# A change to a kernel

A Trainium2 kernel in raw Bass. Each change is traced through the code before it is run; then its result is given, and at the end why.

## The inputs

From the reference program:

~~~python
kernel_name = 'mk_gnn_preln_d2_gnn_r8_4f386d'
_drawn_inputs = setup_inputs
def setup_inputs(seed: int=0):
    np.random.seed(seed)
    _w = jnp.asarray
    def _rec_inputs():
        import jax
        import jax.numpy as jnp
        _gk = jax.random.key(seed)
        x = -0.0005121 + 1.001 * jax.random.normal(jax.random.fold_in(_gk, 1), (12500, 32), jnp.float32)
        src = jax.random.randint(jax.random.fold_in(_gk, 2), (400000,), 0, 12500, jnp.int32)
        dst = jax.random.randint(jax.random.fold_in(_gk, 3), (400000,), 0, 12500, jnp.int32)
        _o = jnp.argsort(dst, stable=True)
        src = src[_o]
        dst = dst[_o]
        edge_attr_32 = -9.77346e-05 + 0.999888 * jax.random.normal(jax.random.fold_in(_gk, 12), (400000, 32), jnp.float32)
        node_vec1 = jax.random.uniform(jax.random.fold_in(_gk, 13), (12500, 1), jnp.float32, 0.0, 0.999991)
        node_vec1_n2 = jax.random.uniform(jax.random.fold_in(_gk, 14), (12500, 1), jnp.float32, 0.0, 0.999991)
        return (x, src, dst, edge_attr_32, node_vec1, node_vec1_n2)
    x, src, dst, edge_attr_32, node_vec1, node_vec1_n2 = _rec_inputs()
    def _L0_gnn_setup():
        import jax, jax.numpy as jnp
        import numpy as np
        N_NODES = 12500
        N_EDGES = 200000
        D_FEAT = 32
        key = jax.random.key(seed)
        k1, k2, k3, k4, k5 = jax.random.split(key, 5)
        src_feats = jax.random.normal(k1, (N_NODES, D_FEAT), dtype=jnp.float32)
        cj = jax.random.uniform(k2, (N_NODES, 1), dtype=jnp.float32)
        ci = jax.random.uniform(k3, (N_NODES, 1), dtype=jnp.float32)
        src_idx = jax.random.randint(k4, (N_EDGES,), 0, N_NODES, dtype=jnp.int32)
        dst_idx = jax.random.randint(k5, (N_EDGES,), 0, N_NODES, dtype=jnp.int32)
        return {'src_feats': src_feats, 'cj': cj, 'ci': ci, 'src_idx': src_idx, 'dst_idx': dst_idx}
    _L0_gnn_all = _L0_gnn_setup()
    _L0_gnn_in = {k: v for k, v in _L0_gnn_all.items() if k in ()}
    del _L0_gnn_all
    def _L1_gnn_setup():
        import jax, jax.numpy as jnp
        import numpy as np
        N_NODES = 6250
        N_EDGES = 200000
        D_FEAT = 32
        key = jax.random.key(seed)
        k1, k2, k3, k4 = jax.random.split(key, 4)
        node_feat = jax.random.normal(k1, (N_NODES, D_FEAT), dtype=jnp.float32)
        edge_feat = jax.random.normal(k2, (N_EDGES, D_FEAT), dtype=jnp.float32)
        eps = jnp.zeros((1,), dtype=jnp.float32)
        src = jax.random.randint(k3, (N_EDGES,), 0, N_NODES, dtype=jnp.int64)
        dst = jax.random.randint(k4, (N_EDGES,), 0, N_NODES, dtype=jnp.int64)
        return {'node_feat': node_feat, 'edge_feat': edge_feat, 'eps': eps, 'src': src, 'dst': dst}
    _L1_gnn_all = _L1_gnn_setup()
    _L1_gnn_in = {k: v for k, v in _L1_gnn_all.items() if k in ('eps',)}
    del _L1_gnn_all
    return {'x': x, 'src': src, 'dst': dst, 'edge_attr_32': edge_attr_32, 'node_vec1': node_vec1, 'node_vec1_n2': node_vec1_n2, 'L1_gnn_eps': _L1_gnn_in['eps']}
def setup_inputs(seed=0):
    import zlib
    import numpy as np
    out = dict(_drawn_inputs(seed))
    spreads = {}
    factors = {}
    for name, (base, spread) in spreads.items():
        noise = np.random.default_rng([zlib.crc32(name.encode()), seed]).standard_normal(out[name].shape)
        drawn = base * np.exp(spread * noise) if base else spread * noise
        out[name] = jnp.asarray(drawn.astype(out[name].dtype))
    for name, factor in factors.items():
        out[name] = (out[name] * factor).astype(out[name].dtype)
    return out
~~~

## The kernel

This version passes the check below. Parts that the changes do not touch are left out, as marked.

~~~python
import concourse.bass as bass
from concourse import mybir
from contextlib import ExitStack
F32 = mybir.dt.float32
I32 = mybir.dt.int32
F16 = mybir.dt.float16
BF16 = mybir.dt.bfloat16
ALU = mybir.AluOpType
ACT = mybir.ActivationFunctionType
AX = mybir.AxisListType.X
LN_EPS = 1e-5
def gnn_two_layers(nc, x, src, dst, edge_attr, node_vec1, node_vec1_n2, eps, out):
    N, F = x.shape
    E = src.shape[0]
    P = 128
    J = 25
    UNITS = E // (P * J)
    SORTED = 3
    PLAIN = 2
    PER = SORTED + PLAIN
    BATCHES = UNITS // PER
# ... lines 22 to 25 left out
    NP = 125
    C = N // NP
    CHUNKS = 4
    CC = C // CHUNKS
    assert N == NP * C and C == CHUNKS * CC
    BUCKETS = C // 2
    TILES = 2 * BUCKETS
    CAP = 2 * P
    SLOTS = TILES * P
    GROUP = 10
    HALF = GROUP // 2
    GROUPS = TILES // GROUP
    assert TILES == GROUPS * GROUP and GROUPS % 2 == 0 and GROUP % 2 == 0
    S = 3
    WIDE = S * F
    WS = 128
    WA = 320
    WT = 224
    UP = WA - WT
    Q = P // F
    QN = (P // Q) * C
# ... lines 47 to 61 left out
    SIDE = 19
    HIGH, LOW = 0, 1
    DIRECTS = 2 * SIDE
    PJ = PLAIN * J
    MID = PJ - DIRECTS
    SUB = 5
    CUTS = (0, 5, 10, 15, 19)
    SIDE_STEPS = len(CUTS) - 1
    SUBS = 2 * SIDE_STEPS
# ... lines 71 to 102 left out
    x_v = x.rearrange("(p c) f -> p c f", c=C)
    out_v = out.rearrange("(p c) f -> p c f", c=C)
    cj_v = node_vec1.rearrange("(p c) o -> p (c o)", c=C)
    ci_v = node_vec1_n2.rearrange("(p c) o -> p (c o)", c=C)
    table0 = nc.dram_tensor("table0", (N, WIDE), BF16, kind="Internal").ap()
# ... lines 108 to 113 stand in the diff
    words = nc.dram_tensor("words", (BATCHES + SPARE, P * PJ), F32, kind="Internal").ap()
    ordered = nc.dram_tensor("ordered", (BATCHES + SPARE, P * PJ), F32, kind="Internal").ap()
# ... lines 116 to 119 left out
    records_b = records[0:BATCHES * SLOTS, :].rearrange("(b p t) w -> b p (t w)", p=P, t=TILES)
    ctx = ExitStack()
    with ctx:
        def sb(name, shape, dt=F32):
            return ctx.enter_context(nc.sbuf_tensor(name, shape, dt))
        def pb(name, shape, dt=F32):
            return ctx.enter_context(nc.psum_tensor(name, shape, dt))
        def sem(name):
            return ctx.enter_context(nc.semaphore(name))
        ident = sb("ident", [P, P])
        ident16 = sb("ident16", [P, P], F16)
        before = sb("before", [P, P], F16)
# ... lines 132 to 139 left out
        row_key = sb("row_key", [NP, 2])
# ... lines 141 to 154 left out
        centered_room = sb("centered", [P, C * F])
# ... lines 156 to 199 left out
        attr = room[:, PLAIN * J * F:2 * PLAIN * J * F].rearrange("p (k j f) -> p k j f", k=PLAIN, j=J)
# ... lines 201 to 203 left out
        record16 = record[:].rearrange("p h t w -> p (h t w)").bitcast(F16).rearrange("p (h t w) -> p h t w", h=2, t=TILES)
# ... lines 205 to 207 left out
        message = sb("message", [P, PLAIN, J, WIDE], BF16)
        GE = GROUP * P
        SIZES = [2 * 2 * GE, 2 * GROUP * WA, MESSAGES * GROUP * WIDE, 2 * GE]
        arena = sb("arena", [P, sum(SIZES)], BF16)
        starts = [sum(SIZES[0:k]) for k in range(len(SIZES))]
        src_onehot = arena[0:NP, 0:SIZES[0]].rearrange("p (k o e) -> p k o e", k=2, o=2)
# ... lines 214 to 218 left out
        key_row = arena[0:NP, starts[3]:starts[3] + SIZES[3]].bitcast(F16).rearrange("p (k e) -> p k e", k=2)
        PIECE = CC * F
        pieces = arena[:, 0:2 * 11 * PIECE].bitcast(F32).rearrange("p (k c f) -> p k c f", c=CC, f=F)
        assert sum(SIZES) >= 2 * 11 * PIECE
        nodes = [pieces[:, k, :, :] for k in range(CHUNKS)]
        product = [pieces[0:NP, k, :, :] for k in range(CHUNKS)]
        squares = [pieces[0:NP, CHUNKS + k, :, :] for k in range(CHUNKS)]
# ... lines 226 to 231 stand in the diff
        row_room = row_order[:].rearrange("p b e -> p (b e)")
        set_left = row_room[:, 0:WIDTH]
# ... lines 234 to 273 left out
        BANK = 512
        key_rows = [pb(f"key_rows{k}", [P, 2 * BANK], F16) for k in range(2)]
# ... lines 276 to 307 left out
        record_loaded = per_layer_half("record_loaded")
        plain_loaded = per_half("plain_loaded")
# ... lines 310 to 316 stand in the diff
        pool_steps = sem("pool_steps")
        ident_ready = sem("ident_ready")
# ... lines 319 to 344 left out
        parts_ready = sem("parts_ready")
        nodes_ready = sem("nodes_ready")
        result_ready = sem("result_ready")
# ... lines 348 to 353 stand in the diff
        dst_onehot_ready = per_layer("dst_onehot_ready")
        dst_paused = per_layer("dst_paused")
# ... lines 356 to 375 left out
        direct_copied_keys = sem("direct_copied_keys")
# ... lines 377 to 394 left out
        far_gathered = per_layer("far_gathered")
# ... lines 396 to 403 stand in the diff
        far_agg = per_layer("far_agg")
# ... lines 405 to 426 left out
        def is_first(b):
            return isinstance(b, int) and b == 0
# ... lines 429 to 450 left out
        def after(b, h, u):
            return b + 1, 1 - h, u + h
        def at_least(eng, semaphore, value):
            if not isinstance(value, int) or value > 0:
                eng.wait_ge(semaphore, value)
# ... lines 456 to 482 left out
        def _(sp):
            def sp_at_least(semaphore, value):
                if not isinstance(value, int) or value > 0:
                    sp.wait_ge(semaphore, value)
                    sp.sem_inc(loads_begun, 1)
            def load_src_sorted(b, h):
                sp.dma_start(src_sorted[:, h, :].rearrange("p (v j) -> p v j", j=J),
                             src_b[bass.ds(b, 1), :, 0:SORTED, :].rearrange("o p v j -> (o p) v j")).then_inc(src_sorted_loaded[h], 16)
            def load_stage(b, h):
                for v in range(SORTED):
                    sp.dma_start(stage[:, h, v * J:(v + 1) * J, 0:F],
                                 attr_b[bass.ds(b, 1), :, v, :, :].rearrange("o p j f -> (o p) j f")).then_inc(stage_loaded[h], 16)
            def fill(b, h):
                sp.dma_start(records_b[bass.ds(b, 1), :, :].rearrange("o p (k n) -> (o p) k n", k=TILES // PAD),
                             pad[:].rearrange("p t w -> p (t w)").unsqueeze(1).to_broadcast([P, TILES // PAD, PAD * ROW])).then_inc(padded[h], 16)
            def load_record(l, b, h):
                sp.dma_start(record[:, h, :, :].rearrange("p t w -> p (t w)"),
                             records_b[bass.ds(b, 1), :, :].rearrange("o p n -> (o p) n")).then_inc(record_loaded[l][h], 16)
            load_src_sorted(0, 0)
            sp.dma_start(dst_first[:], dst.rearrange("(s n) -> s n", n=P * J)[:, 0:2]).then_inc(first_loaded, 16)
            sp.dma_start(dst_all[:, 0:PER, :], dst_pv[:, 0:PER, :]).then_inc(dst0_loaded, 16)
# ... lines 504 to 506 left out
            for k in range(CHUNKS):
                sp.dma_start(xs[:, chunk(k), :], x_v[:, chunk(k), :]).then_inc(x_loaded[k], 16)
            sp.dma_start(cj[:], cj_v).then_inc(small_loaded, 16)
            sp.dma_start(ci[:], ci_v).then_inc(small_loaded, 16)
            sp.dma_start(eps_in[:], eps.partition_broadcast(NP)).then_inc(small_loaded, 16)
            sp.dma_start(dst_all[:, PER:UNITS, :], dst_pv[:, PER:UNITS, :]).then_inc(dst_loaded, 16)
# ... lines 513 to 515 left out
            sp.dma_start(src_plain[:, 0, :].rearrange("p (v j) -> p v j", j=J),
                         src_b[BATCHES - 1, :, SORTED:PER, :]).then_inc(direct_loaded, 16)
# ... lines 518 to 520 left out
            def load_set(nth):
                sp.wait_ge(words_out, 16 * (nth + 2))
                sp.sem_inc(loads_begun, 1)
                sp.dma_start(set_left, words_rows[bass.ds(nth * P, P), :]).then_inc(set_loaded, 16)
            def step0(b, h, u, q, i):
                left = left_after(b)
                if left >= 2:
                    sp_at_least(scans_ready, b + 1)
                    load_src_sorted(b + 2, h)
# ... lines 530 to 541 stand in the diff
                    load_set(q + 2)
                if sorts_ahead(b) and i == 0:
                    sp.wait_ge(set_steps, SET_STEPS * (q + 2))
                    sp.sem_inc(loads_begun, 1)
                    sp.dma_start(ordered_rows[bass.ds((q + 1) * P, P), :], set_left).then_inc(words_out, 16)
                    sp.wait_ge(words_out, 16 * (q + 4))
                    sp.sem_inc(loads_begun, 1)
                    sp.dma_start(row_words, ordered_v[:, bass.ds((q + 1) * SET, SET), :]).then_inc(words_loaded, 16)
            over_fours(sp, step0)
            def load_far(l, s):
                sp.dma_start(src_plain[:, 0, 0:J], src_v[bass.ds(s, 1), :, :].rearrange("o p j -> (o p) j")).then_inc(far_loaded[l], 16)
                sp.dma_start(dst_far[:], dst_v[bass.ds(s, 1), :, :].rearrange("o p j -> (o p) j")).then_inc(far_loaded[l], 16)
                if l == 1:
                    sp.dma_start(attr[:, 0, :, :].rearrange("p j f -> p (j f)"),
                                 attr_v[bass.ds(s, 1), :, :].rearrange("o p n -> (o p) n")).then_inc(far_loaded[l], 16)
# ... lines 557 to 562 left out
            for k in range(PLAIN):
                sp_at_least(gathered[0][k], gathered_by(0, BATCHES - 1, k))
            far_loads(0)
            sp_at_least(wide_picked, DIRECTS * (BATCHES - 1))
            for k in range(CHUNKS):
                sp.dma_start(xs[:, chunk(k), :], x_v[:, chunk(k), :]).then_inc(x_loaded[k], 16)
            def load_plain(b, k):
# ... lines 570 to 576 stand in the diff
                load_plain(0, k)
            load_record(1, 1, 1)
            def step1(b, h, u):
                left = left_after(b)
                if left >= 1:
                    for k in range(PLAIN):
                        sp_at_least(plain_message, 2 * b + k + 1)
# ... lines 584 to 592 left out
            for k in range(CHUNKS):
                sp_at_least(result_ready, k + 1)
                sp.dma_start(out_v[NP // 2:NP, chunk(k), :], xs[NP // 2:NP, chunk(k), :]).then_inc(out_stored, 16)
            sp.wait_ge(out_stored, 32 * CHUNKS)
        @block.gpsimd
        def _(pool):
# ... lines 599 to 629 left out
                pool.memset(least_word[:, q:q + 1], float(groups.start * GROUP_WORDS)).then_inc(bounds_ready, 1)
                pool.memset(beyond_word[:, q:q + 1], float(groups.stop * GROUP_WORDS)).then_inc(bounds_ready, 1)
# ... lines 632 to 644 stand in the diff
                        bass.IndirectOffsetOnAxis(ap=indices[:, j:j + 1], axis=0)).then_inc(landed, 16)
            def scatter(b, h, u):
                at_least(pool, ranked, b)
                pool.wait_ge(stage_loaded[h], 16 * SORTED * u)
                pool.wait_ge(padded[h], 16 * u)
                pool.sem_inc(scatters_begun, 1)
# ... lines 651 to 656 left out
            def step0(b, h, u):
# ... lines 658 to 662 left out
                if is_last(b):
# ... lines 664 to 666 left out
                    pool.wait_ge(direct_done, DIRECTS * b)
# ... lines 668 to 675 left out
            with pool.If(any_beyond(pool) > 0):
                pool.wait_ge(plain_done[0], BATCHES + 1)
# ... lines 678 to 698 left out
        def _(act):
# ... lines 700 to 711 left out
            def table_part1(l, k):
                act.wait_ge(table_ready, l * CHUNKS + k + 1)
                nc.scalar.activation(parts[:, chunk(k), 0:F], centered[:, chunk(k), :], ACT.Copy).then_inc(part1_ready, 1)
            def store_table(l, k):
                if l == 0:
                    act.wait_ge(parts_ready, k + 1)
# ... lines 718 to 721 left out
            def clear_acc(l):
# ... lines 723 to 726 left out
                nc.scalar.activation(acc[:], zero[:, 0:1].to_broadcast([P, ACC]), ACT.Copy).then_inc(acc_zeroed, 1)
            for l in range(LAYERS):
# ... lines 729 to 741 left out
                def copy_keys(b, h, u, g):
                    nth = GROUPS * b + g
                    for k in range(2):
                        act.wait_ge(key_rows_ready[l], 2 * nth + k + 1)
                        if k == 0:
# ... lines 747 to 752 stand in the diff
                    for k in range(2):
                        act.wait_ge(candidates_ready[l], 2 * nth + k + 1)
                        nc.scalar.activation(
                            sorted_message[:, (2 * h + g) % MESSAGES, k * HALF:(k + 1) * HALF, :],
                            candidates[k][:, 0:HALF * WIDE].rearrange("p (t w) -> p t w", t=HALF), ACT.Copy).then_inc(message_ready[l], 1)
# ... lines 758 to 764 left out
                def second_part(b, h, u, g):
                    act.wait_ge(left_ready, GROUPS * b + g + 1)
                    nc.scalar.activation(sorted_message[:, (2 * h + g) % MESSAGES, :, F:2 * F], summed[:, (2 * h + g) % MESSAGES, :, :],
                                         ACT.Copy).then_inc(second_ready, 1)
                def copy_plain(b, k):
# ... lines 770 to 775 left out
                    nc.scalar.activation(plain_sums[:, k, :], plain_agg[k], ACT.Copy).then_inc(plain_copied[l], 1)
                def copy_pair(b):
                    act.wait_ge(direct_done, DIRECTS * (b + 1))
                    at_least(act, plain_joined_ready[0], b)
                    nc.scalar.activation(pair_sums, pair_agg, ACT.Copy).then_inc(plain_copied[0], 1)
                def copy_sorted(b, h):
                    act.wait_ge(sorted_done[l], GROUPS * (b + 1))
                    at_least(act, sorted_joined_ready[l], b)
                    nc.scalar.activation(sorted_sums[:], sorted_agg[h][0:WIDE, 0:WA], ACT.Copy).then_inc(sorted_copied[l], 1)
# ... lines 785 to 790 left out
                act.wait_ge(parts_ready, (l + 1) * CHUNKS)
                if l == 0:
                    act.wait_ge(direct_keyed, 1)
                    act.dma_start(words_v[:, 0:BATCHES, :], row_order[:]).then_inc(words_out, 16)
                    act.dma_start(words_v[:, BATCHES:BATCHES + SPARE, :], row_order[:, 0:SPARE, :]).then_inc(words_out, 16)
# ... lines 796 to 801 left out
                def copy_direct_keys(b, s):
                    act.wait_ge(direct_turned, SUBS * b + s + 1)
                    at_least(act, wide_ready, PAIRS * b + PAIRS_BY[max(s - 1, 0)])
                    n = len(STEPS[s][1]) * P
                    nc.scalar.activation(direct_row[:, s % 2, 0:n], key_rows[s % 2][0:NP, 0:n], ACT.Copy).then_inc(direct_copied_keys, 1)
# ... lines 807 to 813 left out
                def mid_onehots(b, q):
                    some = slice(q * MID // 4, (q + 1) * MID // 4)
                    act.wait_ge(mid_distances_ready, MID // 2 * b + -(-(q + 1) * MID // 8))
# ... lines 817 to 828 left out
                def copy_wide(b, h, n):
                    side, r = TILE_OF[n]
                    act.wait_ge(wide_picked, DIRECTS * b + n + 1)
                    at_least(act, direct_done, DIRECTS * b + n - 3)
                    for m in range(MEMBERS):
                        last = nc.scalar.activation(direct_message[n % DB][:, m * WIDE:(m + 1) * WIDE], candidates[n % 2][:, m * WIDE:(m + 1) * WIDE],
                                                    ACT.Copy, scale=member_is[:, h, side, r if side == HIGH else SIDE - 1 - r, m:m + 1])
# ... lines 836 to 847 stand in the diff
                            copy_direct_keys(b, g - 7)
                        if g + 2 < GROUPS:
# ... lines 850 to 854 left out
                    if not is_last(b):
                        act.wait_ge(rows_sorted, b + 1)
                        for n in range(DIRECTS):
                            s, i = STEP_OF[n]
                            if i == 0 and s + 2 < SUBS:
                                copy_direct_keys(b, s + 2)
                            copy_wide(b, h, n)
                            if n < MID // 2:
# ... lines 863 to 870 stand in the diff
                    else:
                        copy_candidates(*after(b, h, u), 0)
# ... lines 873 to 883 left out
                def window_onehots(b, k):
                    act.wait_ge(distances_ready, (GROUPS - 2) * BATCHES + 2 * b + k + 1)
                    nc.scalar.activation(plain_onehot[:, k, :, :], plain_onehot[:, k, :, :], ACT.Relu,
                                         bias=one[:, 0:1], scale=-1.0).then_inc(plain_onehot_ready[1], 1)
                def step1(b, h, u):
                    def plain_first_part(k):
                        act.wait_ge(plain_sum_ready, 2 * b + k + 1)
                        at_least(act, plain_done[1], 2 * b - 1 + k if not is_first(b) else 0)
                        nc.scalar.activation(message[:, k, :, 0:F], attr[:, k, :, :], ACT.Relu).then_inc(plain_first, 1)
                    def plain_second_part(k):
                        act.wait_ge(plain_left, 2 * b + k + 1)
                        nc.scalar.activation(message[:, k, :, F:2 * F], attr[:, k, :, :], ACT.Copy).then_inc(plain_second, 1)
# ... lines 896 to 925 left out
                over_batches(act, step0 if l == 0 else step1)
# ... lines 927 to 936 stand in the diff
            act.wait_ge(out_stored, 32 * CHUNKS)
        @block.tensor
        def _(pe):
# ... lines 940 to 955 left out
            for l in range(LAYERS):
                def turn_keys(b, h, u, g):
                    nth = GROUPS * b + g
                    if g == 0 and l == 0:
                        pe.wait_ge(record_loaded[0][0], 16 * (b + 1))
                        at_least(pe, direct_copied_keys, SUBS * b)
                    elif g == 0:
                        pe.wait_ge(record_loaded[1][h], 16 * u)
                    for k in range(2):
                        at_least(pe, key_rows_copied[l], 2 * nth - 1 + k if not (isinstance(nth, int) and nth == 0) else 0)
                        for t in range(HALF):
                            tile = g * GROUP + k * HALF + t
# ... lines 968 to 973 stand in the diff
                        pe.wait_ge(parts_ready, (l + 1) * CHUNKS)
                    pe.wait_ge(src_onehot_ready[l], 2 * nth + 2)
                    if l == 0:
                        if g == 0:
                            at_least(pe, wide_copied, DIRECTS * b)
                        for k in range(2):
                            at_least(pe, message_ready[l], 2 * nth - 1 + k if not (isinstance(nth, int) and nth == 0) else 0)
# ... lines 981 to 1032 left out
                def mid_products(b):
                    pe.wait_ge(plain_onehot_ready[0], 4 * b + 4)
                    pe.wait_ge(gathered[0][0], gathered_by(0, b, 0))
                    for j in range(MID):
                        last = nc.tensor.matmul(pair_agg, mid_message[:, j, :], mid_onehot[:, j, :], start=False, stop=False)
                    last.then_inc(plain_done[0], 1)
# ... lines 1039 to 1045 stand in the diff
                    for i, r in enumerate(ranks):
                        nth = r if side == HIGH else SIDE - 1 - r
                        column = direct_key[:, h, side, nth:nth + 1].to_broadcast([P, NP])
                        last = nc.tensor.transpose(key_rows[s % 2][0:NP, i * P:(i + 1) * P], column, ident16[:])
                    last.then_inc(direct_turned, 1)
                def pick_wide(b, n):
# ... lines 1052 to 1054 left out
                    else:
                        pe.wait_ge(wide_copied, DIRECTS * b + n - 1)
# ... lines 1057 to 1067 left out
                def direct_products(b, n):
                    pe.wait_ge(wide_copied, DIRECTS * b + n + 1)
                    pe.wait_ge(direct_onehot_ready, DIRECTS * b + n + 1)
# ... lines 1071 to 1083 left out
                def join_sorted(b):
                    pe.wait_ge(sorted_copied[l], b + 1)
                    if not is_first(b):
                        pe.wait_ge(acc_added[l], sorted_nth(l, b - 1) + 1)
                    nc.tensor.matmul(sorted_joined, join[:], sorted_sums[:], start=True, stop=True).then_inc(sorted_joined_ready[l], 1)
                def step0(b, h, u):
                    if is_last(b):
# ... lines 1091 to 1102 stand in the diff
                            products(b, h, u, g)
                        if g == 1 and not is_first(b):
# ... lines 1105 to 1112 left out
                    else:
                        for n in range(DIRECTS):
# ... lines 1115 to 1119 left out
                            if n == FIRST[SUBS - 2] and left_after(b) >= 2:
                                prefixes(b + 2)
                            pick_wide(b, n)
                            if 1 <= n <= DIRECTS - LATE:
# ... lines 1124 to 1131 stand in the diff
                    if is_last(b):
                        for k in range(PLAIN):
                            join_plain(b, k)
                def step1(b, h, u):
                    def group(g):
                        if ahead(l, b, h, u, g + 6):
                            turn_keys(*ahead(l, b, h, u, g + 6))
# ... lines 1139 to 1176 left out
        def _(dve):
# ... lines 1178 to 1406 left out
            def sort_set(u, some):
# ... lines 1408 to 1414 left out
                for r in some:
# ... lines 1416 to 1418 left out
                    if r < ROUNDS8 - 1:
                        dve.sem_inc(rounds_begun, 1)
# ... lines 1421 to 1434 left out
            def read_words(b, h, n):
# ... lines 1436 to 1465 left out
                for side in range(2):
                    step(nc.vector.tensor_tensor(member_is[:, h, side, :, :], ends(member)[:, side, :].unsqueeze(2).to_broadcast([P, SIDE, MEMBERS]),
                                                 members[:].unsqueeze(1).to_broadcast([P, SIDE, MEMBERS]), ALU.is_equal))
                dve.sem_inc(rows_sorted, 1)
                assert nth[0] == SORT_STEPS, nth
# ... lines 1471 to 1473 left out
            read_words(0, 0, 0)
# ... lines 1475 to 1486 stand in the diff
                    nth = GROUPS * b + g
                    if g == 0:
                        if l == 0:
                            dve.wait_ge(record_loaded[0][0], 16 * (b + 1))
                            if not is_first(b):
                                dve.wait_ge(wide_picked, DIRECTS * (b - 1) + FIRST[LAST_ARENA + 1])
                        else:
                            dve.wait_ge(record_loaded[1][h], 16 * u)
                        nc.vector.tensor_copy(dst_rel[:, h, :], record16[:, h * l, :, 2 * F + 1]).then_inc(dst_rel_ready[l], 1)
# ... lines 1496 to 1510 left out
                def after_first(b, h, u, g):
                    dve.wait_ge(first_ready, GROUPS * b + g + 1)
                    nc.vector.scalar_tensor_tensor(summed[:, (2 * h + g) % MESSAGES, :, :],
                                                   candidates[g % 2][:, 0:GROUP * F].rearrange("p (t f) -> p t f", f=F), 0.0,
                                                   sorted_message[:, (2 * h + g) % MESSAGES, :, 0:F], ALU.max, ALU.subtract).then_inc(left_ready, 1)
                def third_part(b, h, u, g):
                    dve.wait_ge(second_ready, GROUPS * b + g + 1)
                    m = sorted_message[:, (2 * h + g) % MESSAGES, :, :]
                    nc.vector.tensor_tensor(m[:, :, 2 * F:3 * F], summed[:, (2 * h + g) % MESSAGES, :, :], m[:, :, F:2 * F],
                                            ALU.subtract).then_inc(message_ready[1], 1)
# ... lines 1521 to 1536 left out
                def wide_onehots(b, s):
                    side, ranks, where = STEPS[s]
                    dve.wait_ge(direct_copied_keys, SUBS * b + s + 1)
                    held = [k for k in range(s) if ROOMS[k] == where]
                    if held:
                        dve.wait_ge(wide_picked, DIRECTS * b + FIRST[held[-1] + 1])
# ... lines 1543 to 1642 left out
                def step1(b, h, u):
# ... lines 1644 to 1647 left out
                    def plain_after_first(k):
                        dve.wait_ge(plain_first, 2 * b + k + 1)
                        nc.vector.scalar_tensor_tensor(attr[:, k, :, :], attr[:, k, :, :], 0.0, message[:, k, :, 0:F],
                                                       ALU.max, ALU.subtract).then_inc(plain_left, 1)
                    def plain_third(k):
                        dve.wait_ge(plain_second, 2 * b + k + 1)
                        nc.vector.tensor_tensor(message[:, k, :, 2 * F:3 * F], attr[:, k, :, :], message[:, k, :, F:2 * F],
                                                ALU.subtract).then_inc(plain_message, 1)
# ... lines 1656 to 1695 left out
                with dve.If(any_beyond(dve) > 0):
                    dve.sem_inc(far_added[l], 1)
                    with dve.Fori(0, UNITS) as s:
                        dve.wait_ge(far_loaded[l], (32 if l == 0 else 48) * (s + 1))
                        keys = key[:, bass.ds(s, 1), :].rearrange("p o j -> p (o j)")
                        nc.vector.tensor_scalar(far, keys, float(WS), None, ALU.is_ge).then_inc(far_steps[l], 1)
                        dve.wait_ge(far_steps[l], 2 * s + 1)
                        nc.vector.scalar_tensor_tensor(far_dst, dst_far[:], 1.0, far, ALU.add, ALU.mult).then_inc(far_steps[l], 1)
# ... lines 1704 to 1713 stand in the diff
                            with dve.Fori(0, KQ) as k:
                                done = s * FARS + q * KQ + k
                                dve.wait_ge(far_steps[l], 2 * s + 2)
                                nc.vector.tensor_scalar(far_key, far_dst, far_start[:, bass.ds(q * KQ + k, 1)], 1.0,
                                                        ALU.subtract, ALU.subtract).then_inc(far_key_ready[l], 1)
# ... lines 1719 to 1728 left out
                dve.sem_inc(acc_final, 1)
                dve.wait_ge(carry_ready, l + 1)
                link(nc.vector.tensor_tensor(acc[:, 0:WA], acc[:, 0:WA], sorted_joined, ALU.add))
                def read_nodes(k):
                    turned = acc[:, 0:QN].rearrange("p (r c) -> p c r", c=C)[:, chunk(k), :]
                    nc.vector.transpose(nodes[k], turned).then_inc(nodes_ready, 1)
# ... lines 1735 to 1774 left out
~~~

## The check

Each version is built for the chip and then run in the instruction-level simulator with its race detector on. The run must end, and the outputs must be finite and agree with the reference within bounds. A version can fail by a data race, a semaphore race, a deadlock, NaN or inf, wrong values, a read of memory that it has not written, or a refusal by the build. The simulator fills memory that was never written with NaN and refuses most reads of bytes that still belong to an earlier tile.

## Change 1, to the kernel above

~~~diff
--- before.py
+++ after.py
@@ -108,6 +108,9 @@
     table1 = nc.dram_tensor("table1", (N, F), F32, kind="Internal").ap()
     table0_v = table0.rearrange("(p c) f -> p c f", c=C)
     table1_v = table1.rearrange("(p c) f -> p c f", c=C)
+    turned = nc.dram_tensor("turned", (BATCHES, TILES * P), F16, kind="Internal").ap()
+    turned_t = turned.rearrange("b (t e) -> b t e", t=TILES)
+    turned_g = turned.rearrange("b (g e) -> (b g) e", g=GROUPS)
     records = nc.dram_tensor("records", (BATCHES * SLOTS + 2 * SE * P, ROW), F32, kind="Internal").ap()
     SET = 4
     SPARE = -BATCHES % SET
@@ -226,6 +229,12 @@
         left_over = [pieces[0:NP, 2 * CHUNKS + k, :, :] for k in range(3)]
         spread = arena[0:UNITS, 0:2 * P].bitcast(F32)
         plain_key = sb("plain_key", [P, PLAIN, J])
+        keys_turned = sb("keys_turned", [TILES, P], F16)
+        KEY_ROOMS = 4
+        more_rows = centered_room[0:NP, :].bitcast(F16)[:, 2 * C * F - 2 * GE:2 * C * F].rearrange("p (k e) -> p k e", k=2)
+        assert MID * WT <= 2 * C * F - 2 * GE
+        def key_of(l, g):
+            return more_rows[:, g % 2, :] if l == 0 and g % KEY_ROOMS >= 2 else key_row[:, g % 2, :]
         row_order = sb("row_order", [P, BATCHES, PJ])
         least_word = sb("least_word", [P, PJ], BF16)
         beyond_word = sb("beyond_word", [P, PJ], BF16)
@@ -310,7 +319,6 @@
         gathered = per_layer_half("gathered")
         table_stored = per_layer("table_stored")
         scatters_begun = sem("scatters_begun")
-        gathers_begun = sem("gathers_begun")
         loads_begun = sem("loads_begun")
         consts_ready = sem("consts_ready")
         ln_eps_ready = sem("ln_eps_ready")
@@ -348,6 +356,8 @@
         out_stored = sem("out_stored")
         key_rows_ready = per_layer("key_rows_ready")
         key_rows_copied = per_layer("key_rows_copied")
+        keys_stored = sem("keys_stored")
+        keys_loaded = [sem(f"keys_loaded_{k}") for k in range(KEY_ROOMS)]
         src_onehot_ready = per_layer("src_onehot_ready")
         candidates_ready = per_layer("candidates_ready")
         dst_rel_ready = per_layer("dst_rel_ready")
@@ -396,8 +406,6 @@
         far_steps = per_layer("far_steps")
         far_sum = sem("far_sum")
         far_first = sem("far_first")
-        far_left = sem("far_left")
-        far_second = sem("far_second")
         far_message = sem("far_message")
         far_key_ready = per_layer("far_key_ready")
         far_onehot = per_layer("far_onehot")
@@ -530,12 +538,26 @@
                 sp_at_least(scattered[h], 16 * SE * u)
                 if is_first(b):
                     sp_at_least(direct_keyed, 1)
-                sp_at_least(key_rows_ready[0], 2 * GROUPS * b)
+                sp_at_least(key_rows_ready[0], b)
                 sp_at_least(dst_onehot_ready[0], GROUPS * b)
                 load_record(0, b, 0)
                 if left >= 2:
                     load_stage(b + 2, h)
                     fill(b + 2, h)
+                if is_first(b):
+                    sp_at_least(parts_ready, CHUNKS)
+                sp.wait_ge(key_rows_copied[0], b + 1)
+                sp.sem_inc(loads_begun, 1)
+                sp.dma_start(turned_t[bass.ds(b, 1), :, :].rearrange("o t e -> (o t) e"), keys_turned[:]).then_inc(keys_stored, 16)
+                sp.wait_ge(keys_stored, 16 * (b + 1))
+                sp.sem_inc(loads_begun, 1)
+                for g in range(GROUPS):
+                    nth = GROUPS * b + g
+                    if g == 0:
+                        sp_at_least(src_onehot_ready[0], 2 * GROUPS * b)
+                    elif g >= KEY_ROOMS:
+                        sp_at_least(src_onehot_ready[0], 2 * (nth - KEY_ROOMS + 1))
+                    sp.dma_start(key_of(0, g), turned_g[bass.ds(nth, 1), :].to_broadcast([NP, GE])).then_inc(keys_loaded[g % KEY_ROOMS], 16)
                 if is_first(b):
                     load_set(1)
                 if sorts_ahead(b) and i == 1:
@@ -570,7 +592,7 @@
                 sp.dma_start(src_plain[:, k, 0:J], src_v[bass.ds(unit_of(b, k), 1), :, :].rearrange("o p j -> (o p) j")).then_inc(plain_loaded[k], 16)
                 sp.dma_start(attr[:, k, :, :].rearrange("p j f -> p (j f)"),
                              attr_v[bass.ds(unit_of(b, k), 1), :, :].rearrange("o p n -> (o p) n")).then_inc(plain_loaded[k], 16)
-            sp_at_least(key_rows_ready[0], 2 * GROUPS * BATCHES)
+            sp_at_least(key_rows_ready[0], BATCHES)
             sp_at_least(dst_onehot_ready[0], GROUPS * BATCHES)
             load_record(1, 0, 0)
             for k in range(PLAIN):
@@ -632,13 +654,13 @@
             pool.iota(members[:], pattern=[[1, MEMBERS]], base=0, channel_multiplier=0,
                       allow_small_or_imprecise_dtypes=True).then_inc(bounds_ready, 1)
             def gather_mid(h):
-                pool.sem_inc(gathers_begun, 1)
+                pool.sem_inc(scatters_begun, 1)
                 for j in range(MID):
                     pool.indirect_dma_start(
                         mid_message[:, j, :], None, table0,
                         bass.IndirectOffsetOnAxis(ap=mid_src[:, h, j:j + 1], axis=0)).then_inc(gathered[0][0], 16)
             def gather(l, k, tiles, landed, indices):
-                pool.sem_inc(gathers_begun, 1)
+                pool.sem_inc(scatters_begun, 1)
                 for j in tiles:
                     pool.indirect_dma_start(
                         message[:, k, j, :] if l == 0 else rows[:, k, j, :], None, table0 if l == 0 else table1,
@@ -747,6 +769,10 @@
                             at_least(act, src_onehot_ready[l], 2 * nth - 2)
                         nc.scalar.activation(key_row[:, g % 2, k * HALF * P:(k + 1) * HALF * P],
                                              key_rows[k][0:NP, 0:HALF * P], ACT.Copy).then_inc(key_rows_copied[l], 1)
+                def copy_turned(b):
+                    act.wait_ge(key_rows_ready[0], b + 1)
+                    at_least(act, keys_stored, 16 * b)
+                    nc.scalar.activation(keys_turned[:], key_rows[0][0:TILES, 0:P], ACT.Copy).then_inc(key_rows_copied[0], 1)
                 def copy_candidates(b, h, u, g):
                     nth = GROUPS * b + g
                     at_least(act, sorted_done[l], nth - 3)
@@ -836,12 +862,9 @@
                     last.then_inc(wide_copied, 1)
                 def step0(b, h, u):
                     if is_first(b):
-                        copy_keys(b, h, u, 0)
-                        copy_keys(b, h, u, 1)
+                        copy_turned(b)
                         copy_candidates(b, h, u, 0)
                     def group(g):
-                        if g + 3 < GROUPS:
-                            copy_keys(b, h, u, g + 3)
                         if g >= 1 and g + 1 < GROUPS:
                             tile_onehot(b, g + 1)
                         if g in (7, 8) and not is_last(b):
@@ -863,8 +886,8 @@
                                 mid_distances(b, h, range(2 * n, 2 * n + 2))
                             if n in (3, 5, 8, 10):
                                 mid_onehots(b, (3, 5, 8, 10).index(n))
-                            if n in (DIRECTS - 3, DIRECTS - 2):
-                                copy_keys(*after(b, h, u), n - (DIRECTS - 3))
+                            if n == DIRECTS - 3:
+                                copy_turned(b + 1)
                     if is_last(b):
                         for k in range(PLAIN):
                             copy_plain(b, k)
@@ -927,10 +950,10 @@
                 if l == 1:
                     with act.If(any_beyond(act) > 0):
                         with act.Fori(0, UNITS) as s:
-                            act.wait_ge(far_sum, s + 1)
+                            act.wait_ge(far_sum, 2 * s + 1)
                             nc.scalar.activation(message[:, 0, :, 0:F], attr[:, 0, :, :], ACT.Relu).then_inc(far_first, 1)
-                            act.wait_ge(far_left, s + 1)
-                            nc.scalar.activation(message[:, 0, :, F:2 * F], attr[:, 0, :, :], ACT.Copy).then_inc(far_second, 1)
+                            act.wait_ge(far_sum, 2 * s + 2)
+                            nc.scalar.activation(message[:, 0, :, F:2 * F], attr[:, 0, :, :], ACT.Copy).then_inc(far_first, 1)
             for k in range(CHUNKS):
                 act.wait_ge(result_ready, k + 1)
                 act.dma_start(out_v[0:NP // 2, chunk(k), :], xs[0:NP // 2, chunk(k), :]).then_inc(out_stored, 16)
@@ -968,6 +991,10 @@
                             column = record16[:, h * l, tile, 2 * F:2 * F + 1].to_broadcast([P, NP])
                             last = nc.tensor.transpose(key_rows[k][0:NP, t * P:(t + 1) * P], column, ident16[:])
                         last.then_inc(key_rows_ready[l], 1)
+                def turn_all(b):
+                    pe.wait_ge(record_loaded[0][0], 16 * (b + 1))
+                    at_least(pe, direct_copied_keys, SUBS * b)
+                    nc.tensor.transpose(key_rows[0][0:TILES, 0:P], record16[:, 0, :, 2 * F], ident16[:]).then_inc(key_rows_ready[0], 1)
                 def pick(b, h, u, g):
                     nth = GROUPS * b + g
                     if isinstance(nth, int) and nth == 0:
@@ -1039,7 +1066,7 @@
                 def turn_direct_keys(b, h, s):
                     pe.wait_ge(rows_sorted, b + 1)
                     if s < 2:
-                        pe.wait_ge(key_rows_copied[0], 2 * GROUPS * (b + 1))
+                        pe.wait_ge(key_rows_copied[0], b + 1)
                     else:
                         pe.wait_ge(direct_copied_keys, SUBS * b + s - 1)
                     side, ranks, _ = STEPS[s]
@@ -1091,12 +1118,9 @@
                         pe.wait_ge(most_ready, 1)
                         nc.tensor.transpose(most_ps, most[:], ident[:]).then_inc(most_turned, 1)
                     if is_first(b):
-                        turn_keys(b, h, u, 0)
-                        turn_keys(b, h, u, 1)
+                        turn_all(b)
                         pick(b, h, u, 0)
                     def group(g):
-                        if g + 3 < GROUPS:
-                            turn_keys(b, h, u, g + 3)
                         if g in (7, 8) and not is_last(b):
                             turn_direct_keys(b, h, g - 7)
                         if g >= 0:
@@ -1124,8 +1148,8 @@
                                 direct_products(b, n - 1)
                             if n == FIRST[3]:
                                 mid_products(b)
-                            if n in (DIRECTS - 3, DIRECTS - 2):
-                                turn_keys(*after(b, h, u), n - (DIRECTS - 3))
+                            if n == DIRECTS - 3:
+                                turn_all(b + 1)
                         pick(*after(b, h, u), 0)
                         for n in range(DIRECTS - LATE, DIRECTS):
                             direct_products(b, n)
@@ -1475,12 +1499,16 @@
             for l in range(LAYERS):
                 def src_onehots(b, h, u, g):
                     nth = GROUPS * b + g
-                    dve.wait_ge(key_rows_copied[l], 2 * nth + 2)
+                    if l == 0:
+                        uses = len(range(g % KEY_ROOMS, GROUPS, KEY_ROOMS))
+                        dve.wait_ge(keys_loaded[g % KEY_ROOMS], 16 * (uses * b + g // KEY_ROOMS + 1))
+                    else:
+                        dve.wait_ge(key_rows_copied[l], 2 * nth + 2)
                     if l == 0 and g == 0 and not is_first(b):
                         dve.wait_ge(wide_picked, DIRECTS * (b - 1) + FIRST[LAST_ARENA + 1])
                     at_least(dve, candidates_ready[l], 2 * nth - 2 if l == 0 else nth - 1)
                     for o in range(2):
-                        nc.vector.tensor_scalar(src_onehot[:, g % 2, o, :], key_row[:, g % 2, :], row_key[0:NP, o:o + 1],
+                        nc.vector.tensor_scalar(src_onehot[:, g % 2, o, :], key_of(l, g), row_key[0:NP, o:o + 1],
                                                 None, ALU.is_equal).then_inc(src_onehot_ready[l], 1)
                         dve.wait_ge(src_onehot_ready[l], 2 * nth + o + 1)
                 def dst_onehots(b, h, u, g):
@@ -1704,10 +1732,10 @@
                         if l == 1:
                             dve.wait_ge(far_gathered[l], 16 * J * (s + 1))
                             nc.vector.tensor_tensor(attr[:, 0, :, :], attr[:, 0, :, :], rows[:, 0, :, :], ALU.add).then_inc(far_sum, 1)
-                            dve.wait_ge(far_first, s + 1)
+                            dve.wait_ge(far_first, 2 * s + 1)
                             nc.vector.scalar_tensor_tensor(attr[:, 0, :, :], attr[:, 0, :, :], 0.0, message[:, 0, :, 0:F],
-                                                           ALU.max, ALU.subtract).then_inc(far_left, 1)
-                            dve.wait_ge(far_second, s + 1)
+                                                           ALU.max, ALU.subtract).then_inc(far_sum, 1)
+                            dve.wait_ge(far_first, 2 * s + 2)
                             nc.vector.tensor_tensor(message[:, 0, :, 2 * F:3 * F], attr[:, 0, :, :], message[:, 0, :, F:2 * F],
                                                     ALU.subtract).then_inc(far_message, 1)
                         with dve.Fori(0, Q) as q:
~~~

### Trace

1. The hunks in order.
 - DRAM tensor `turned` (25 x 12800, F16), with views by tile and by group.
 - SBUF `keys_turned` [100,128]; `more_rows` over the top of `centered_room`; selector `key_of`.
 - `gathers_begun`, `far_left` and `far_second` removed; `keys_stored` and four `keys_loaded` added.
 - SP `step0`: waits `key_rows_ready[0] >= b`, stores `keys_turned`, then issues ten broadcast loads before `load_set`. The layer 1 prelude waits for BATCHES.
 - Pool: `sem_inc` moves to `scatters_begun`.
 - ACT: `copy_turned` replaces the layer 0 `copy_keys`; far waits renumbered.
 - PE: `turn_all` replaces the layer 0 `turn_keys`; `turn_direct_keys` waits `b + 1`.
 - DVE: `src_onehots` waits `keys_loaded` and reads `key_of`; far waits renumbered.

2. Sizes. E=400000, so UNITS=125 and BATCHES=25. C=100, so TILES=100, GROUPS=10 and GE=1280. One row of `turned` has 12800 elements. Tile t, element e sits at 128t+e, and group g starts at 1280g, which is tile 10g. The old layout put tile `k * HALF + t` at that multiple of P, so the key order is the same.

3. The transpose. `record16[:, 0, :, 2 * F]` is [128,100], a strided SBUF read. Its transpose is [100,128], and the output `key_rows[0][0:TILES, 0:P]` is F16, matching its F16 input. The Trainium skill says a 2-byte transpose writes pairs as aligned words, and a unit-step run of 128 elements from the start of the tensor meets that. ACT reads PSUM and writes F16 SBUF, which is legal. Row t holds column t for all 128 partitions, as wanted.

4. Can `keys_turned` be overwritten before it is stored? `copy_turned(b)` has `at_least(act, keys_stored, 16 * b)`: none for b=0, 16 for b=1, 384 for b=24. One store of 16 follows each copy, so every earlier store has landed. SP waits `key_rows_copied[0], b + 1`, then `keys_stored, 16 * (b + 1)` before reading `turned`. The Trainium skill asks for a full-count wait between dependent DMAs, and this is that wait.

5. The four rooms. g=0,4,8 share room 0; g=1,5,9 share room 1; 2,6 and 3,7 use the other two. `key_of` gives `key_row` for residues 0 and 1 and `more_rows` for 2 and 3, halves by g%2, so four distinct places.
 `uses` is 3,3,2,2. At b=0, g=0 waits 16, g=4 waits 32 and g=8 waits 48 on room 0. At b=1, g=0 waits 16*(3+0+1)=64. At b=24, g=7 on room 3 waits 16*(48+1+1)=800, and 25*2 loads give 800.
 Is a semaphore shared by two loads in flight? Load g=4 waits `src_onehot_ready >= 2*(10b+1)`, so group 0's comparisons are done, and they waited on the first load. At g=0, `2 * GROUPS * b` covers all of the earlier batch, and g=1..3 follow on the same sequencer. Each room has one load outstanding, so neither write-after-read nor count is ambiguous.

6. `more_rows` against `centered_room`. In F16 the room has 6400 per partition, and the rows take 3840 to 6400. The assert has MID=12, WT=224: 2688 <= 3840. The prelude reads `centered` in `table_part1`; SP waits `parts_ready, CHUNKS` at the first batch, and the table parts are finished by then. The other aliases of that room are in lines left out. For layer 1, the last comparisons of layer 0 are DVE instructions with their own `src_onehot_ready` waits.

7. `key_row` lies in the arena. `pieces` also covers it, and `parts_ready` again precedes the first load. Wide one-hots of the previous batch may use the arena too. SP's loads for b+1 follow `key_rows_copied[0] >= b + 2`; that copy is issued at n = 35 after `copy_wide`, whose wait is `wide_picked >= 38b + 36`. The old `copy_keys` wrote group 0 at the same place, so the order is as tight as before. Layer 1's key copies on ACT start after `parts_ready, (l + 1) * CHUNKS`.

8. PSUM banks. `turn_direct_keys` at s<2 waits `key_rows_copied[0], b + 1`, so the copy of batch b is over. `turn_all(b + 1)` waits `direct_copied_keys, SUBS * (b + 1)`, all eight copies. Layer 1's first `turn_keys` has no copy wait, but PE's last layer 0 picks wait for `src_onehot_ready`, then `keys_loaded`, SP, `key_rows_copied`: ordered.

9. Record reuse. SP waits `key_rows_ready[0] >= b`. One increment per batch makes b=1 need one transpose, and the final wait 25. `dst_onehot_ready` is kept for the other column. Closed by that line.

10. Does the new chain cycle across batches? PE at n=35 of batch b needs record b+1. SP issues it after `dst_onehot_ready >= 10(b+1)`, as before. After that load SP only issues stage and fill, then waits for ACT's copy, which waits for that PE transpose. Then `src_onehots` of group 0 gets its key and `pick(*after(b, h, u), 0)` proceeds. There is no loop here.

11. SP now stays longer in `step0(b)`. Load g=9 waits `2*(10b+6)`, the comparisons of group 5. `load_src_sorted(b + 2)` therefore goes out after group 5 of batch b-1; PE wants `prefixes(b + 2)` late in batch b, so it is in time.
 More delicate is `load_set(1)`, now behind the ten loads. If DVE waits for `set_loaded` before group 5's one-hots of batch 0, SP waits for 12 on `src_onehot_ready` while DVE waits for SP. The same holds for `load_set(q + 2)` at i == 1. The calls of `sort_set` that wait for these loads stand in lines left out (1543-1642), so this can be neither shown nor excluded. The `set_steps` wait was already on SP and needs only that DVE finishes the sort.

12. Far path. DVE increments `far_sum` at the add and at the subtraction: 2s+1, 2s+2. ACT waits exactly these and raises `far_first` to 2s+1, 2s+2, which DVE waits in turn. One engine increments each, alternating, so no wait is met early. `far_message` is untouched. The Pool's `sem_inc` change shows no wait on `scatters_begun` in printed lines.

13. Semaphores go three down and five up, net two; the Trainium skill gives 256 per core, and the total cannot be formed. `keys_turned` costs 256 bytes per partition. The local `turned` in `read_nodes` shadows nothing that is used there. The stride-0 source of the broadcast is allowed for a DMA source.

14. Weighing. Counts, rooms, layout and bank order all close. The riskiest new access is the broadcast load into `key_of(0, g)`, closed by `sp_at_least(src_onehot_ready[0], 2 * (nth - KEY_ROOMS + 1))` for g of 4 or more, and at g=0 by `2 * GROUPS * b`, which also covers g=1 to 3. The remaining fault that could come first is a hang from SP holding `load_set` behind the key loads. The printed lines show no cycle, so a pass is the forecast.

Verdict before the run: it passes the check (chance of passing: 68 in 100).

### Result

The version passed the check. It also gave the right result on a Trainium2 chip.

## Why change 1 passed

A near version failed with a semaphore race:

~~~text
SemaphoreRace: DVE (I-24122) waits for semaphore $173 keys_loaded >= 16, which can be met by SP (I-96) (incremented it to 16) and also by SP (I-99) (incremented it to 64): on hardware the wait may pass after either.
~~~

From that version to this one (the hunks that bear on the fault; 6 others are left out):

~~~diff
--- before.py
+++ after.py
@@ -359,5 +358,5 @@
         key_rows_copied = per_layer("key_rows_copied")
         keys_stored = sem("keys_stored")
-        keys_loaded = sem("keys_loaded")
+        keys_loaded = [sem(f"keys_loaded_{k}") for k in range(KEY_ROOMS)]
         src_onehot_ready = per_layer("src_onehot_ready")
         candidates_ready = per_layer("candidates_ready")
@@ -554,10 +551,12 @@
                 sp.dma_start(turned_t[bass.ds(b, 1), :, :].rearrange("o t e -> (o t) e"), keys_turned[:]).then_inc(keys_stored, 16)
                 sp.wait_ge(keys_stored, 16 * (b + 1))
+                sp.sem_inc(loads_begun, 1)
                 for g in range(GROUPS):
                     nth = GROUPS * b + g
-                    sp_at_least(src_onehot_ready[0], 2 * (nth - KEY_ROOMS + 1))
                     if g == 0:
-                        sp.sem_inc(loads_begun, 1)
-                    sp.dma_start(key_of(0, g), turned_g[bass.ds(nth, 1), :].to_broadcast([NP, GE])).then_inc(keys_loaded, 16)
+                        sp_at_least(src_onehot_ready[0], 2 * GROUPS * b)
+                    elif g >= KEY_ROOMS:
+                        sp_at_least(src_onehot_ready[0], 2 * (nth - KEY_ROOMS + 1))
+                    sp.dma_start(key_of(0, g), turned_g[bass.ds(nth, 1), :].to_broadcast([NP, GE])).then_inc(keys_loaded[g % KEY_ROOMS], 16)
                 if is_first(b):
                     load_set(1)
@@ -1502,5 +1501,6 @@
                     nth = GROUPS * b + g
                     if l == 0:
-                        dve.wait_ge(keys_loaded, 16 * (nth + 1))
+                        uses = len(range(g % KEY_ROOMS, GROUPS, KEY_ROOMS))
+                        dve.wait_ge(keys_loaded[g % KEY_ROOMS], 16 * (uses * b + g // KEY_ROOMS + 1))
                     else:
                         dve.wait_ge(key_rows_copied[l], 2 * nth + 2)
~~~

The easiest place to break is counting the ten broadcast loads in a batch. In the near version all ten raised one `keys_loaded`, and its wait `2 * (nth - KEY_ROOMS + 1)` is zero or below for g=0 to 3 at b=0. So four DMAs were in flight, taking the count from 0 to 64. The message names this: DVE's wait for 16 can be met by I-96, which raised it to 16, or by I-99, which raised it to 64. The Trainium skill gives the rule: one semaphore per in-flight slot, since a DMA's increments arrive engine by engine and a later DMA can fill an earlier one's count.

Here `keys_loaded[g % KEY_ROOMS]` gives each room its own count. A room's next load is held by `2 * (nth - KEY_ROOMS + 1)` for g of 4 or more, and at g=0 by `2 * GROUPS * b`, which on the same sequencer also covers g=1 to 3. Those counts come from DVE's `is_equal` comparisons, which follow DVE's wait on that room's previous load. So each room has one load outstanding, and `16 * (uses * b + g // KEY_ROOMS + 1)` can be met by one load only. The same waits protect the room's bytes from being overwritten early.

The trace in hindsight. The forecast was right. Step 5 decided it: rooms 0 and 1 take three loads per batch, rooms 2 and 3 two, and at b=24, g=7 the target is 800 after 50 loads.

Step 7, "the order is as tight as before", holds for group 0 only. The old code copied group 1 at n=36, after `wide_picked` of 38b+37; its load now needs the copy at n=35, after 38b+36.

Steps 6, 7 and 11 rested on left-out lines: other aliases of the room, the arena's other users, and the calls of `sort_set`, whose place in the left-out block was a guess. The simulator run shows no hang from `load_set` behind the key loads and no race on those bytes; the chip run ended with the right result.

To carry over. When copies into a rotating set of rooms become DMA loads, check that each room has its own semaphore, unless each wait takes the total of the loads in flight, or each load is ordered after the earlier loads' increments or after the waits that count them, and that its next load waits for work that itself waited on the previous load.
